# A change to a kernel

A Trainium2 kernel in Tile for eight cores. Each change is traced through the code before it is run; then its result is given, and at the end why.

## The inputs

From the reference program:

~~~python
kernel_name = 'mk_recurrent_d1_jaxref_r8_b58ba0'
_drawn_inputs = setup_float32
def setup_float32(seed: int=0):
    np.random.seed(seed)
    _w = jnp.asarray
    def _L0_attn_setup():
        import jax, jax.numpy as jnp
        import numpy as np
        EMBED_DIM = 256
        NUM_HEADS = 32
        HEAD_DIM = EMBED_DIM // NUM_HEADS
        BATCH = 2
        SEQ_LEN = 256
        key = jax.random.key(0)
        ks = jax.random.split(key, 5)
        scale = 1.0 / np.sqrt(EMBED_DIM)
        x = jax.random.normal(ks[0], (BATCH, SEQ_LEN, EMBED_DIM), dtype=jnp.float32)
        Wq = jax.random.normal(ks[1], (EMBED_DIM, EMBED_DIM), dtype=jnp.float32) * scale
        Wk = jax.random.normal(ks[2], (EMBED_DIM, EMBED_DIM), dtype=jnp.float32) * scale
        Wv = jax.random.normal(ks[3], (EMBED_DIM, EMBED_DIM), dtype=jnp.float32) * scale
        Wo = jax.random.normal(ks[4], (EMBED_DIM, EMBED_DIM), dtype=jnp.float32) * scale
        return {'x': x, 'Wq': Wq, 'Wk': Wk, 'Wv': Wv, 'Wo': Wo}
    _L0_attn_in = _L0_attn_setup()
    def _L0_ffn_setup():
        import jax, jax.numpy as jnp
        import numpy as np
        N_GROUP = 8
        TOPK_GROUP = 3
        TOP_K = 6
        ROUTED_SCALE = 1.0
        key = jax.random.key(0)
        ks = jax.random.split(key, 8)
        B, S, H, I, E = (2, 256, 256, 128, 32)
        SI = 2 * I
        s = 0.02
        return {'hidden_states': jax.random.normal(ks[0], (B, S, H), jnp.float32), 'gate_weight': jax.random.normal(ks[1], (E, H), jnp.float32) * s, 'w1': jax.random.normal(ks[2], (E, I, H), jnp.float32) * s, 'w2': jax.random.normal(ks[3], (E, H, I), jnp.float32) * s, 'w3': jax.random.normal(ks[4], (E, I, H), jnp.float32) * s, 'sw1': jax.random.normal(ks[5], (SI, H), jnp.float32) * s, 'sw2': jax.random.normal(ks[6], (H, SI), jnp.float32) * s, 'sw3': jax.random.normal(ks[7], (SI, H), jnp.float32) * s}
    _L0_ffn_in = _L0_ffn_setup()
    _d = {'L0_attn_x': _L0_attn_in['x'], 'L0_attn_Wq': _L0_attn_in['Wq'], 'L0_attn_Wk': _L0_attn_in['Wk'], 'L0_attn_Wv': _L0_attn_in['Wv'], 'L0_attn_Wo': _L0_attn_in['Wo'], 'L0_ffn_gate_weight': _L0_ffn_in['gate_weight'], 'L0_ffn_w1': _L0_ffn_in['w1'], 'L0_ffn_w2': _L0_ffn_in['w2'], 'L0_ffn_w3': _L0_ffn_in['w3'], 'L0_ffn_sw1': _L0_ffn_in['sw1'], 'L0_ffn_sw2': _L0_ffn_in['sw2'], 'L0_ffn_sw3': _L0_ffn_in['sw3']}
    _x0 = _d['L0_attn_x']
    _d['L0_attn_x'] = jax.random.normal(jax.random.fold_in(jax.random.key(0), 1), (8, 512, 256), dtype=_x0.dtype)
    del _x0
    return _d
def setup_float32(seed=0):
    import zlib
    import numpy as np
    out = dict(_drawn_inputs(seed))
    spreads = {}
    factors = {'L0_attn_Wq': 7.196,
     'L0_attn_Wk': 7.267,
     'L0_attn_Wv': 7.167,
     'L0_attn_Wo': 7.189,
     'L0_ffn_gate_weight': 8.0,
     'L0_ffn_w1': 8.0,
     'L0_ffn_w2': 8.0,
     'L0_ffn_w3': 8.0,
     'L0_ffn_sw1': 7.606,
     'L0_ffn_sw2': 7.551,
     'L0_ffn_sw3': 7.53}
    for name, (base, spread) in spreads.items():
        noise = np.random.default_rng([zlib.crc32(name.encode()), seed]).standard_normal(out[name].shape)
        drawn = base * np.exp(spread * noise) if base else spread * noise
        out[name] = jnp.asarray(drawn.astype(out[name].dtype))
    for name, factor in factors.items():
        out[name] = (out[name] * factor).astype(out[name].dtype)
    return out
def setup_inputs():
    return {k: jnp.asarray(v).astype(jnp.bfloat16) for k, v in setup_float32(0).items()}
~~~

## The kernel

This version passes the check below. Lines that stand in the diff are not repeated here, as marked.

~~~python
import numpy as np
# ... lines 2 to 8 stand in the diff
ALU = mybir.AluOpType
ACT = mybir.ActivationFunctionType
X = mybir.AxisListType.X
GROUPS = [list(range(8))]
ALL = ("core_a", "core_b", "hbm")
# ... lines 14 to 22 stand in the diff
        "L0_attn_Wv": (ALL, None),
# ... lines 24 to 29 stand in the diff
        _body(tc, nc, ins, outs[0])
def _body(tc, nc, ins, out):
    from contextlib import ExitStack
    x_d = ins["L0_attn_x"]
    act = nc.scalar.activation
    ISC = float(1.0 / np.sqrt(8.0))
    V, P_, T = nc.vector, nc.gpsimd, nc.tensor
    with ExitStack() as st:
        sb = st.enter_context(tc.sbuf_pool(name="sb", bufs=1))
        wk = st.enter_context(tc.sbuf_pool(name="wk", bufs=3))
        dr = st.enter_context(tc.tile_pool(name="dr", bufs=1, space=bass.MemoryType.DRAM))
        ps_m = st.enter_context(tc.psum_pool(name="ps_m", bufs=2))
        ps_h = st.enter_context(tc.psum_pool(name="ps_h", bufs=2))
        ps_y = st.enter_context(tc.psum_pool(name="ps_y", bufs=2))
        def S(name, shape, dt=BF):
            return sb.tile(shape, dt, name=name)
        gw = S("gw", [32, 256])
        xb = S("xb", [128, 4, 256])
        w1n = S("w1n", [128, 4, 256])
        w3n = S("w3n", [128, 4, 256])
        w2n = S("w2n", [128, 4, 2, 128])
        wq, wkk, wo = [S(n, [128, 2, 256]) for n in ("wq", "wkk", "wo")]
        sw1, sw3, sw2, wv = [S(n, [32, 256]) for n in ("sw1", "sw3", "sw2", "wv")]
        ones = S("ones", [128, 128])
        ident = S("ident", [128, 128])
        identr = S("identr", [128, 128], F32R)
        zer = S("zer", [128, 256])
        scr = S("scr", [128, 1], F32)
        epst = S("epst", [128, 1], F32)
        wsend = S("wsend", [128, 4, 768])
        wa0 = S("wa0", [128, 8, 512])
        wb0 = S("wb0", [128, 8, 256])
        wall = [None] + [S(f"wall{c}", [128, 8, 768]) for c in range(1, 4)]
# ... lines 63 to 79 stand in the diff
            for e in range(a, b):
                ld(out=w2n[:, e], in_=w2v[:, e])
        def ldk(t, key):
            ld(out=t[:], in_=ins[key].rearrange("(k p) f -> p k f", p=128))
        ldw(ld, 0, 1)
        ldk(wkk, "L0_attn_Wk")
        ldk(wq, "L0_attn_Wq")
        ldw(ld, 1, 2)
# ... lines 88 to 100 stand in the diff
        wps = ps_m.tile([128, 256], F32, name="wps", tag="m")
        def warm(n, wps):
            for _ in range(n):
                T.matmul(wps[:], zer[:, 0:128], zer[:], start=True, stop=True)
        warm(10, wps)
        rr = [0]
        def hp(shape, dt, name):
            rr[0] += 1
            k = rr[0] % 3
            if k == 0:
                return ps_m.tile(shape, dt, name=name, tag="m")
            return ps_h.tile(shape, dt, name=name, tag=("h1", "h3")[k - 1])
        def cp(eng, o, i):
            if eng is nc.scalar:
                eng.copy(out=o, in_=i)
            else:
                eng.tensor_copy(out=o, in_=i)
        def transposes(blocks, dst, eng, name, alloc=None):
            n = len(blocks)
            w = blocks[0].shape[0]
            p = (alloc or hp)([128, n, w], BF, name)
            for q, b in enumerate(blocks):
                T.transpose(p[:, q, :], b, ident[:w, :w])
            cp(eng, dst, p[:])
        def mp(shape, dt, name):
            return ps_m.tile(shape, dt, name=name, tag="m")
        def yp(shape, dt, name):
            return ps_y.tile(shape, dt, name=name, tag="y")
        gT = S("gT", [128, 2, 32])
        xrT = S("xrT", [128, 2, 512])
        for k in range(2):
            transposes([xb[:, j, k * 128 : (k + 1) * 128] for j in range(4)],
                       xrT[:, k, :].rearrange("p (j t) -> p j t", j=4), nc.scalar, f"xrp{k}")
            if k == 0:
                transposes([gw[:, q * 128 : (q + 1) * 128] for q in range(2)], gT[:], nc.scalar, "gTp")
        st6 = S("st6", [128, 4, 6], F32)
        mv = S("mv", [128, 4, 2], F32)
        for j in range(4):
            V.bn_stats(out=st6[:, j, :], in_=xb[:, j, :])
        for j in range(4):
            V.bn_aggr(out=mv[:, j, :], in_=st6[:, j, :])
        rstd = S("rstd", [128, 4], F32)
        std = S("std", [128, 4], F32)
        act(out=std[:], in_=mv[:, :, 1], func=ACT.Sqrt, bias=epst[:])
        def wblocks(c):
# ... lines 146 to 159 stand in the diff
            if c == 5:
                P_.tensor_copy(out=shT[:].rearrange("p q (r i) -> p q r i", r=8),
                               in_=sall[:].rearrange("p r q i -> p q r i"))
        xc = S("xc", [128, 3, 256], F32)
        P_.tensor_tensor(out=xc[:], in0=xb[:, 1:4, :], in1=mv[:, 1:4, 0:1].to_broadcast([128, 3, 256]),
                         op=ALU.subtract)
        b0 = wblocks(0)
        transposes(b0[:4], wsend[:, 0, 0:512].rearrange("p (q i) -> p q i", q=4), nc.vector, "wp0a")
        transposes(b0[4:], wsend[:, 0, 512:768].rearrange("p (q i) -> p q i", q=2), nc.scalar, "wp0b")
        act(out=scr[:], in_=scr[:], func=ACT.Exp)
        wsendout(0)
        wsendout(4)
        lg_ps = hp([128, 5, 32], F32, "lg_ps")
        for k in range(2):
            T.matmul(lg_ps[:, 4, :], ones[:], gT[:, k, :], start=(k == 0), stop=(k == 1))
        for j in range(4):
            for k in range(2):
                T.matmul(lg_ps[:, j, :], xrT[:, k, j * 128 : (j + 1) * 128], gT[:, k, :],
                         start=(k == 0), stop=(k == 1))
        w1_ps = yp([128, 6, 128], BF, "w1_ps")
        for q, b in enumerate(wblocks(1)):
            T.transpose(w1_ps[:, q, :], b, ident[:])
        s_ps = mp([128, 8, 32], BF, "ssp")
        for q in range(8):
# ... lines 184 to 190 stand in the diff
        mg = S("mg", [128, 4, 32], F32)
# ... lines 192 to 239 stand in the diff
        den = S("den", [128, 4], F32)
# ... lines 241 to 278 stand in the diff
            for eb in range(2):
                for k in range(2):
                    T.matmul(M_ps[:, eb, :], G[:, k, eb * 128 : (eb + 1) * 128], wk32[:, k, :],
                             start=(k == 0), stop=(k == 1))
            cp(nc.scalar, M[:], M_ps[:])
        def e_S():
            S_ps = yp([128, 2, 256], F32, "S_ps")
            for eb in range(2):
                for k in range(2):
                    T.matmul(S_ps[:, eb, :], wq32[:, k, eb * 128 : (eb + 1) * 128], M[:, k, :],
                             start=(k == 0), stop=(k == 1))
            V.tensor_reduce(out=smax[:], in_=S_ps[:], axis=X, op=ALU.max)
            V.tensor_scalar(out=smax[:], in0=smax[:], scalar1=-ISC, scalar2=None, op0=ALU.mult)
            att["S"] = S_ps
        def e_exp():
            S_ps = att["S"]
# ... lines 295 to 385 stand in the diff
        def e_wos():
            V.reciprocal(out=zrow[:], in_=zrow[:])
            for eb in range(2):
                V.tensor_scalar(out=wos[:, eb, :], in0=wo[:, eb, :], scalar1=zrow[:, eb : eb + 1],
                                scalar2=None, op0=ALU.mult)
        def e_P():
            P_ps = mp([128, 2, 256], F32, "P_ps")
            for fb in range(2):
                for k in range(2):
                    T.matmul(P_ps[:, fb, :], A[:, k, fb * 128 : (fb + 1) * 128], wos[:, k, :],
                             start=(k == 0), stop=(k == 1))
            cp(nc.scalar, P[:], P_ps[:])
        def e_R():
            R_ps = mp([128, 2, 256], F32, "R_ps")
            for eb in range(2):
                for k in range(2):
                    T.matmul(R_ps[:, eb, :], shT[:, 6 + k, eb * 128 : (eb + 1) * 128], P[:, k, :], start=(k == 0), stop=(k == 1))
            cp(nc.scalar, Rt[:], R_ps[:])
        def e_s(jp):
            s_ps = mp([128, 2, 256], F32, "s_ps")
            for jj in range(2):
                for k in range(2):
                    j = jp * 2 + jj
# ... lines 409 to 454 stand in the diff
~~~

## The check

Each version is built for the chip and then run in the instruction-level simulator with its race detector on. The run must end, and the outputs must be finite and agree with the reference within bounds. A version can fail by a data race, a semaphore race, a deadlock, NaN or inf, wrong values, a read of memory that it has not written, or a refusal by the build. The simulator fills memory that was never written with NaN and refuses most reads of bytes that still belong to an earlier tile. Tile gives a tile its slot at its first write; tiles of one tag take their slots in the order in which the code first writes them, while other ready work may be reordered; a deadlock over slots is found when the kernel is built.

## Change 1, to the kernel above

~~~diff
--- before.py
+++ after.py
@@ -2,7 +2,7 @@
 import concourse.bass as bass
 import concourse.tile as tile
 from concourse import mybir
-from concourse.masks import make_identity
+from concourse.masks import make_identity, make_upper_triangular
 BF = mybir.dt.bfloat16
 F32 = mybir.dt.float32
 F32R = mybir.dt.float32r
@@ -14,9 +14,6 @@
 def input_shard_spec():
     return {
         "L0_attn_x": (ALL, None, None),
-        "L0_ffn_w1": (ALL, None, None),
-        "L0_ffn_w2": (ALL, None, None),
-        "L0_ffn_w3": (ALL, None, None),
         "L0_ffn_sw1": (ALL, None),
         "L0_ffn_sw2": (ALL, None),
         "L0_ffn_sw3": (ALL, None),
@@ -24,6 +21,8 @@
     }
 ENG = mybir.EngineType
 NTANH = 3
+NDIRECT = 4
+CAP = 128
 def kernel(tc: tile.TileContext, ins: dict, outs: list) -> None:
     nc = tc.nc
     with tc.manual_schedule(engines={ENG.PE, ENG.Activation, ENG.DVE, ENG.Pool, ENG.SP}):
@@ -63,17 +62,17 @@
         ssend = S("ssend", [128, 8, 32])
         sall = S("sall", [128, 8, 8, 32])
         shT = S("shT", [128, 8, 256])
-        cebc = S("cebc", [128, 32, 512])
         s_sb = S("s_sb", [128, 4, 256])
-        pieces = [(0, 2), (2, 1), (3, 1)]
+        pieces = [(0, 2), (2, 2)]
         osb = [S(f"osb{i}", [128, n, 256]) for i, (j0, n) in enumerate(pieces)]
         oall = [S(f"oall{i}", [128, 8, n, 256]) for i, (j0, n) in enumerate(pieces)]
+        pid = nc.sync.partition_id()
         ld = nc.sync.dma_start
         nc.scalar.dma_start(out=gw[:], in_=ins["L0_ffn_gate_weight"][:, :])
         ld(out=xb[:], in_=x_d[0, :, :].rearrange("(p j) e -> p j e", j=4))
-        w1v = ins["L0_ffn_w1"].rearrange("e i h -> i e h")
-        w3v = ins["L0_ffn_w3"].rearrange("e i h -> i e h")
-        w2v = ins["L0_ffn_w2"].rearrange("e (k p) i -> p e k i", p=128)
+        w1v = ins["L0_ffn_w1"].rearrange("(c r) i h -> i r c h", r=8)[:, bass.ds(pid, 1)].rearrange("i r c h -> i (r c) h")
+        w3v = ins["L0_ffn_w3"].rearrange("(c r) i h -> i r c h", r=8)[:, bass.ds(pid, 1)].rearrange("i r c h -> i (r c) h")
+        w2v = ins["L0_ffn_w2"].rearrange("(c r) (k p) i -> p r c k i", r=8, p=128)[:, bass.ds(pid, 1)].rearrange("p r c k i -> p (r c) k i")
         def ldw(ld, a, b):
             ld(out=w1n[:, a:b], in_=w1v[:, a:b])
             ld(out=w3n[:, a:b], in_=w3v[:, a:b])
@@ -88,13 +87,17 @@
         ldw(ld, 2, 4)
         ldk(wo, "L0_attn_Wo")
         cc = st.enter_context(tc.collective(
-            replica_groups=GROUPS, shared_outs=[w[:] for w in [wa0, wb0, sall] + wall[1:] + oall], sems=10))
+            replica_groups=GROUPS, shared_outs=[w[:] for w in [wa0, wb0, sall] + wall[1:] + oall], sems=16))
         V.memset(zer[:], 0.0)
         V.memset(scr[:], 1.0)
         V.memset(ones[:], 1.0)
         V.memset(epst[:], 1e-5)
         act(out=scr[:], in_=scr[:], func=ACT.Sqrt)
         make_identity(nc, ident[:])
+        tri = S("tri", [128, 128])
+        make_upper_triangular(nc, tri[:], diag=False)
+        iota = S("iota", [128, 2, 128])
+        P_.iota(iota[:], pattern=[[1, 256]], base=0, channel_multiplier=0, allow_small_or_imprecise_dtypes=True)
         P_.tensor_copy(out=identr[:], in_=ident[:])
         for t, key in ((sw1, "L0_ffn_sw1"), (sw3, "L0_ffn_sw3"), (sw2, "L0_ffn_sw2"), (wv, "L0_attn_Wv")):
             nc.gpsimd.dma_start(out=t[:], in_=ins[key][:, :])
@@ -146,14 +149,17 @@
             b = [w1n[:, c, k * 128 : (k + 1) * 128] for k in range(2)]
             b += [w3n[:, c, k * 128 : (k + 1) * 128] for k in range(2)]
             return b + [w2n[:, c, k, :] for k in range(2)]
-        def weights(c, eng, alloc=None):
-            transposes(wblocks(c), wsend[:, c, :].rearrange("p (q i) -> p q i", q=6), eng, f"wp{c}", alloc)
+        def weights(c, eng, alloc=None, q0=0):
+            transposes(wblocks(c)[q0:], wsend[:, c, q0 * 128 :].rearrange("p (q i) -> p q i", i=128), eng, f"wp{c}", alloc)
         winc = [None] * 6
         def wsendout(c):
             dst, src = {0: (wa0, wsend[:, 0, 0:512]), 4: (wb0, wsend[:, 0, 512:768]),
                         5: (sall, ssend[:].rearrange("p q i -> p (q i)"))}.get(c) or (wall[c], wsend[:, c, :])
             d = dst[:].rearrange("p r q i -> p r (q i)") if c == 5 else dst[:]
             winc[c] = cc.remote_dma_broadcast_einops(d, src, remote_sem=cc.sems[c], repeat="R p f -> S p R f")
+        def wsendpart(a, b):
+            return cc.remote_dma_broadcast_einops(wall[1][:, :, a:b], wsend[:, 1, a:b], remote_sem=cc.sems[1],
+                                                  repeat="R p f -> S p R f")
         def wwait(c):
             dst = {0: wa0, 4: wb0, 5: sall}.get(c) or wall[c]
             cc.wait_inc(cc.sems[c], winc[c], acquire=[dst[:]])
@@ -184,7 +190,7 @@
             src = (sw1, sw3, sw2, wv)[q // 2]
             T.transpose(s_ps[:, q, :], src[:, (q % 2) * 128 : (q % 2 + 1) * 128], ident[:32, :32])
         wps2 = yp([128, 256], F32, "wps2")
-        warm(18, wps2)
+        warm(4, wps2)
         V.reciprocal(out=rstd[:], in_=std[:])
         nmr = S("nmr", [128, 4], F32)
         V.scalar_tensor_tensor(out=nmr[:], in0=mv[:, :, 0], scalar=-1.0, in1=rstd[:], op0=ALU.mult, op1=ALU.mult)
@@ -192,48 +198,68 @@
         V.tensor_tensor(out=mg[:], in0=lg_ps[:, 4:5, :].to_broadcast([128, 4, 32]),
                         in1=mv[:, :, 0:1].to_broadcast([128, 4, 32]), op=ALU.mult)
         xnr = S("xnr", [128, 4, 256], F32R)
+        xnb = S("xnb", [128, 4, 256])
         xnT = S("xnT", [128, 2, 512])
         P_.tensor_tensor(out=xnr[:, 1:4, :], in0=xc[:], in1=rstd[:, 1:4].unsqueeze(2).to_broadcast([128, 3, 256]),
                          op=ALU.mult)
         wq32 = S("wq32", [128, 2, 256], F32R)
         wk32 = S("wk32", [128, 2, 256], F32R)
-        P_.tensor_copy(out=wk32[:], in_=wkk[:])
-        P_.tensor_copy(out=wq32[:], in_=wq[:])
+        def e_xnb(j):
+            V.tensor_scalar(out=xnb[:, j, :], in0=xb[:, j, :], scalar1=rstd[:, j : j + 1],
+                            scalar2=nmr[:, j : j + 1], op0=ALU.mult, op1=ALU.add)
         L = S("L", [128, 4, 32], F32)
         V.tensor_tensor(out=L[:], in0=lg_ps[:, 0:4, :], in1=mg[:], op=ALU.subtract)
+        e_xnb(0)
         gm = S("gm", [128, 4, 8], F32)
         V.tensor_reduce(out=gm[:].rearrange("p j g -> p (j g)"),
                         in_=L[:].rearrange("p j (g q) -> p (j g) q", q=4), axis=X, op=ALU.max)
+        e_xnb(1)
         g8 = S("g8", [128, 4, 8], F32)
         for j in range(4):
             V.max(out=g8[:, j, :], in_=gm[:, j, :])
         ex = S("ex", [128, 4, 32], F32)
+        msk = S("msk", [128, 4, 8])
+        V.tensor_tensor(out=msk[:], in0=gm[:], in1=g8[:, :, 2:3].to_broadcast([128, 4, 8]), op=ALU.is_ge)
         nb = S("nb", [128, 4], F32)
         V.scalar_tensor_tensor(out=nb[:], in0=g8[:, :, 0], scalar=-1.0, in1=rstd[:], op0=ALU.mult, op1=ALU.mult)
         zz = S("zz", [128, 4], F32)
-        def xnr_act(j):
-            act(out=xnr[:, j, :], in_=xb[:, j, :], func=ACT.Identity, bias=nmr[:, j : j + 1], scale=rstd[:, j : j + 1])
-        xnr_act(0)
+        rank_ps = mp([128, 4, 8], F32, "rank_ps")
+        T.matmul(rank_ps[:].rearrange("p j g -> p (j g)"), tri[:], msk[:].rearrange("p j g -> p (j g)"),
+                 start=True, stop=False, skip_group_check=True)
+        for j in (1, 3):
+            T.matmul(rank_ps[:, j, :], ones[:], msk[:, j - 1, :], start=False, stop=True, skip_group_check=True)
+        act(out=xnr[:, 0, :], in_=xb[:, 0, :], func=ACT.Identity, bias=nmr[:, 0:1], scale=rstd[:, 0:1])
         for j in range(4):
             act(out=ex[:, j, :], in_=L[:, j, :], func=ACT.Exp, bias=nb[:, j : j + 1], scale=rstd[:, j : j + 1],
                 accum_out=zz[:, j : j + 1])
         ind = S("ind", [128, 4, 8], F32)
         V.tensor_tensor(out=ind[:], in0=gm[:], in1=g8[:, :, 2:3].to_broadcast([128, 4, 8]), op=ALU.is_lt)
+        e_xnb(2)
         ml = S("ml", [128, 4, 32], F32)
         V.scalar_tensor_tensor(
             out=ml[:].rearrange("p j (g q) -> p (j g) q", q=4),
             in0=ind[:].rearrange("p j g -> p (j g)").unsqueeze(2).to_broadcast([128, 32, 4]),
             scalar=-1e30, in1=L[:].rearrange("p j (g q) -> p (j g) q", q=4), op0=ALU.mult, op1=ALU.add)
+        e_xnb(3)
+        pos = S("pos", [128, 4, 8], F32)
+        V.scalar_tensor_tensor(out=pos[:], in0=ind[:], scalar=1000.0, in1=rank_ps[:], op0=ALU.mult, op1=ALU.add)
         m8 = S("m8", [128, 4, 8], F32)
         for j in range(4):
             V.max(out=m8[:, j, :], in_=ml[:, j, :])
+        Gt = S("Gt", [128, 4, 8, 128])
+        def onehot(eng, out, j, g, ch=0):
+            eng.tensor_scalar(out=out, in0=iota[:, ch, :], scalar1=pos[:, j, g : g + 1], scalar2=None, op0=ALU.is_equal)
+        def onehots(g):
+            for j in range(4):
+                onehot(P_, Gt[:, j, g, :], j, g)
+        for g in range(2):
+            for j in range(2):
+                onehot(V, Gt[:, j, g, :], j, g)
         sel = S("sel", [128, 4, 32], F32)
         V.tensor_tensor(out=sel[:], in0=ml[:], in1=m8[:, :, 5:6].to_broadcast([128, 4, 32]), op=ALU.is_ge)
-        for k in range(2):
-            xp = hp([128, 4, 128], F32R, f"xnp{k}")
-            for j in range(4):
-                T.transpose(xp[:, j, :], xnr[:, j, k * 128 : (k + 1) * 128], identr[:])
-            cp((nc.vector, nc.scalar)[k], xnT[:, k, :].rearrange("p (j t) -> p j t", j=4), xp[:])
+        for g in range(2):
+            for j in range(2, 4):
+                onehot(V, Gt[:, j, g, :], j, g)
         V.tensor_tensor(out=sel[:], in0=sel[:], in1=ex[:], op=ALU.mult)
         ss = S("ss", [128, 4], F32)
         V.tensor_reduce(out=ss[:], in_=sel[:], axis=X, op=ALU.add)
@@ -241,38 +267,70 @@
         V.scalar_tensor_tensor(out=den[:], in0=zz[:], scalar=1e-20, in1=ss[:], op0=ALU.mult, op1=ALU.add)
         V.reciprocal(out=den[:], in_=den[:])
         comb = S("comb", [128, 4, 32])
-        V.tensor_tensor(out=comb[:].rearrange("p j (c r) -> p j r c", r=8),
-                        in0=sel[:].rearrange("p j (r c) -> p j r c", c=4),
-                        in1=den[:].unsqueeze(2).unsqueeze(3).to_broadcast([128, 4, 8, 4]), op=ALU.mult)
+        V.tensor_tensor(out=comb[:], in0=sel[:], in1=den[:].unsqueeze(2).to_broadcast([128, 4, 32]), op=ALU.mult)
+        onehots(2)
+        P_.tensor_copy(out=wk32[:], in_=wkk[:])
+        onehots(3)
+        P_.tensor_copy(out=wq32[:], in_=wq[:])
         cp(nc.vector, wsend[:, 1, :].rearrange("p (q i) -> p q i", q=6), w1_ps[:])
         wsendout(1)
+        for g in range(4, 8):
+            onehots(g)
         G = S("G", [128, 2, 256], F32R)
+        xg = S("xg", [128, 16, 2, 128])
+        Sg = S("Sg", [128, 8, 512])
+        csl = S("csl", [128, 64])
+        cT = S("cT", [64, 128])
+        ce_d = dr.tile([64, 128], BF, name="ce_d")
+        cebc = S("cebc", [128, 64, 128])
+        def gather(ps, half, onehot_of):
+            for k in range(2):
+                for jj in range(2):
+                    T.matmul(ps[:, k, :], xnb[:, half * 2 + jj, k * 128 : (k + 1) * 128], onehot_of(jj),
+                             start=(jj == 0), stop=(jj == 1))
+        def prep_x(half, gs, eng=None, alloc=None):
+            n = len(gs)
+            ps = (alloc or mp)([128, n, 2, 128], F32, "xg_ps")
+            for i, g in enumerate(gs):
+                gather(ps[:, i], half, lambda jj: Gt[:, half * 2 + jj, g, :])
+            cp(eng or nc.scalar, xg[:, half * 8 + gs[0] : half * 8 + gs[0] + n], ps[:])
+        def prep_S(g, eng=None):
+            ps = mp([128, 4, 128], BF, "S_ps")
+            for j in range(4):
+                T.transpose(ps[:, j, :], Gt[:, j, g, :], ident[:])
+            cp(eng or nc.scalar, Sg[:, g, :].rearrange("p (j t) -> p j t", j=4), ps[:])
+        def e_ce():
+            ps = mp([128, 2, 8, 4], F32, "csl_ps")
+            for half in range(2):
+                for g in range(8):
+                    for jj in range(2):
+                        j = half * 2 + jj
+                        T.matmul(ps[:, half, g, :], Gt[:, j, g, :], comb[:, j, 4 * g : 4 * g + 4],
+                                 start=(jj == 0), stop=(jj == 1))
+            V.tensor_copy(out=csl[:], in_=ps[:].rearrange("p a g q -> p (a g q)"))
+            cT_ps = mp([64, 128], BF, "cT_ps")
+            T.transpose(cT_ps[:], csl[:], ident[:])
+            V.tensor_copy(out=cT[:], in_=cT_ps[:])
+            ld(out=ce_d[:], in_=cT[:])
+            for lo, hi in ((8, 16), (16, 32), (40, 64)):
+                ld(out=cebc[:, lo:hi, :], in_=ce_d[lo:hi, :].partition_broadcast(128))
+        prep_x(0, [0, 1], alloc=hp)
+        xnT_ps = hp([128, 2, 4, 128], BF, "xnT_ps")
+        for k in range(2):
+            for j in range(4):
+                T.transpose(xnT_ps[:, k, j, :], xnb[:, j, k * 128 : (k + 1) * 128], ident[:])
         cp(nc.scalar, ssend[:], s_ps[:])
         G_ps = yp([128, 2, 256], F32, "G_ps")
         for eb in range(2):
             for j in range(4):
                 T.matmul(G_ps[:, eb, :], xnr[:, j, eb * 128 : (eb + 1) * 128], xnr[:, j, :],
                          start=(j == 0), stop=(j == 3))
+        cp(nc.scalar, G[:], G_ps[:])
+        cp(nc.scalar, xnT[:].rearrange("p k (j t) -> p k j t", j=4), xnT_ps[:])
         M = S("M", [128, 2, 256], F32R)
         A = S("A", [128, 2, 256])
         smax = S("smax", [128, 2], F32)
         zrow = S("zrow", [128, 2], F32)
-        cT = S("cT", [32, 4, 128])
-        ce_d = dr.tile([32, 512], BF, name="ce_d")
-        def e_ce():
-            cT_ps = mp([32, 4, 128], BF, "cT_ps")
-            for j in range(4):
-                T.transpose(cT_ps[:, j, :], comb[:, j, :], ident[:])
-            V.tensor_copy(out=cT[:], in_=cT_ps[:])
-            ld(out=ce_d[:], in_=cT[:].rearrange("e j t -> e (j t)"))
-            for lo, hi in ((8, 12), (12, 20)):
-                ld(out=cebc[:, lo:hi, 0:256], in_=ce_d[lo:hi, 0:256].partition_broadcast(128))
-        def e_ce0b():
-            nc.gpsimd.dma_start(out=cebc[:, 20:32, 0:256], in_=ce_d[20:32, 0:256].partition_broadcast(128))
-        def e_ce1():
-            for lo in (0, 16):
-                nc.gpsimd.dma_start(out=cebc[:, lo : lo + 16, 256:512],
-                                    in_=ce_d[lo : lo + 16, 256:512].partition_broadcast(128))
         att = {}
         def e_M():
             M_ps = yp([128, 2, 256], F32, "M_ps")
@@ -295,91 +353,154 @@
             for eb in range(2):
                 act(out=A[:, eb, :], in_=S_ps[:, eb, :], func=ACT.Exp, bias=smax[:, eb : eb + 1], scale=ISC,
                     accum_out=zrow[:, eb : eb + 1])
-        def ce_pe(step):
-            n = 2 * step
-            cps = mp([128, 2, 256], F32, "cps")
-            for q in range(2):
-                for j in range(2):
-                    T.matmul(cps[:, q, j * 128 : (j + 1) * 128],
-                             comb[:, j, n + q : n + q + 1].to_broadcast([128, 128]), ident[:], start=True, stop=True)
-            act(out=cebc[:, n : n + 2, 0:256], in_=cps[:], func=ACT.Copy, scale=0.5 if step < NTANH else 1.0)
         SH = -1
-        def units(piece, step):
-            if step == SH:
+        def units(g):
+            if g == SH:
                 return [([shT[:, k, q * 128 : (q + 1) * 128] for k in range(2)],
                          [shT[:, 2 + k, q * 128 : (q + 1) * 128] for k in range(2)],
-                         shT[:, 4 + q, :]) for q in range(2)], None
-            per = 2 if pieces[piece][1] == 2 else 4
-            n0 = step * per
+                         shT[:, 4 + q, :]) for q in range(2)]
+            c, kk = divmod(g, 2)
+            u, w2, o = (wa0, wb0, 0) if c == 0 else (wall[c], wall[c], 512)
             r = []
-            for n in range(n0, n0 + per):
-                w = wall[n // 8][:, n % 8, :] if n >= 8 else wa0[:, n, :]
-                r.append(([w[:, k * 128 : (k + 1) * 128] for k in range(2)],
-                          [w[:, 256 + k * 128 : 256 + (k + 1) * 128] for k in range(2)],
-                          w[:, 512:768] if n >= 8 else wb0[:, n, :]))
-            return r, n0
-        def front(piece, step):
-            j0, nt = pieces[piece]
-            t0, nk = j0 * 128, nt * 128
-            us, n0 = units(piece, step)
+            for q in range(4):
+                e = kk * 4 + q
+                r.append(([u[:, e, k * 128 : (k + 1) * 128] for k in range(2)],
+                          [u[:, e, 256 + k * 128 : 256 + (k + 1) * 128] for k in range(2)],
+                          w2[:, e, o : o + 256]))
+            return r
+        def weigh(g, half, onehot_of, scale):
+            ps = mp([128, 4, 128], F32, "cb_ps")
+            for q in range(4):
+                for jj in range(2):
+                    j = half * 2 + jj
+                    T.matmul(ps[:, q, :], comb[:, j, 4 * g + q : 4 * g + q + 1].to_broadcast([128, 128]),
+                             onehot_of(jj), start=(jj == 0), stop=(jj == 1))
+            cb = wk.tile([128, 4, 128], BF, name="cb", tag="cb")
+            act(out=cb[:], in_=ps[:], func=ACT.Copy, scale=scale)
+            return cb[:]
+        def hidden(g, rhs, nk, cbc_of, tanh=False, mid=()):
+            us = units(g)
             nu = len(us)
             h1 = ps_h.tile([128, nu, nk], F32, name="h1", tag="h1")
             h3 = ps_h.tile([128, nu, nk], F32, name="h3", tag="h3")
             for q, (a, b, _) in enumerate(us):
                 for k in range(2):
-                    T.matmul(h1[:, q, :], a[k], xnT[:, k, t0 : t0 + nk], start=(k == 0), stop=(k == 1))
+                    T.matmul(h1[:, q, :], a[k], rhs[k], start=(k == 0), stop=(k == 1))
             for q, (a, b, _) in enumerate(us):
                 for k in range(2):
-                    T.matmul(h3[:, q, :], b[k], xnT[:, k, t0 : t0 + nk], start=(k == 0), stop=(k == 1))
-            g = wk.tile([128, nu, nk], BF, name="g", tag="g")
+                    T.matmul(h3[:, q, :], b[k], rhs[k], start=(k == 0), stop=(k == 1))
+            gt = wk.tile([128, nu, nk], BF, name="g", tag="g")
             h = wk.tile([128, nu, nk], BF, name="h", tag="h")
-            tanh = piece == 0 and 0 <= step < NTANH
             if tanh:
                 th = wk.tile([128, nu, nk], F32, name="th", tag="th")
                 act(out=th[:], in_=h1[:], func=ACT.Tanh, scale=0.5)
+                V.scalar_tensor_tensor(out=gt[:], in0=th[:], scalar=1.0, in1=h1[:], op0=ALU.add, op1=ALU.mult)
             else:
-                act(out=g[:], in_=h1[:], func=ACT.Silu)
-            for f in mid.get((piece, step), []):
+                act(out=gt[:], in_=h1[:], func=ACT.Silu)
+            cbc = cbc_of()
+            for f in mid:
                 f()
-            if n0 is None:
-                V.tensor_tensor(out=h[:], in0=h3[:], in1=g[:], op=ALU.mult)
-            else:
-                u = wk.tile([128, nu, nk], BF, name="u", tag="u")
-                V.tensor_tensor(out=u[:], in0=h3[:], in1=cebc[:, n0 : n0 + nu, t0 : t0 + nk], op=ALU.mult)
-                if tanh:
-                    V.scalar_tensor_tensor(out=g[:], in0=th[:], scalar=1.0, in1=h1[:], op0=ALU.add, op1=ALU.mult)
-                V.tensor_tensor(out=h[:], in0=u[:], in1=g[:], op=ALU.mult)
+            if cbc is None:
+                V.tensor_tensor(out=h[:], in0=h3[:], in1=gt[:], op=ALU.mult)
+                return h
+            u = wk.tile([128, nu, nk], BF, name="u", tag="u")
+            V.tensor_tensor(out=u[:], in0=h3[:], in1=cbc, op=ALU.mult)
+            V.tensor_tensor(out=h[:], in0=u[:], in1=gt[:], op=ALU.mult)
             return h
-        ys = [None] * 3
-        A0 = list(range(16))
-        orders = [A0[:13] + [SH] + A0[13:], [0, 1, 2, SH, 3, 4, 5, 6, 7], [0, 1, 2, 3, 4, 5, 6, 7, SH]]
-        oinc = [None] * 3
-        def back(piece, step, h):
-            us, _ = units(piece, step)
-            nt = pieces[piece][1]
-            first, lst = step == orders[piece][0], step == orders[piece][-1]
+        ys = [None, None]
+        steps = ([(0, 0), (1, 0), (0, 1), (1, 1)] + [(g, 0) for g in range(2, 8)] + [(SH, 0)]
+                 + [(g, 1) for g in range(2, 8)] + [(SH, 1)])
+        def front(i):
+            g, half = steps[i]
+            if g == SH:
+                return hidden(g, [xnT[:, k, half * 256 : half * 256 + 256] for k in range(2)], 256, lambda: None)
+            def cbc_of():
+                if i < NDIRECT:
+                    return weigh(g, half, lambda jj: Gt[:, half * 2 + jj, g, :], 0.5 if i < NTANH else 1.0)
+                r0 = (half * 8 + g) * 4
+                return cebc[:, r0 : r0 + 4, :]
+            return hidden(g, [xg[:, half * 8 + g, k, :] for k in range(2)], 128, cbc_of, tanh=i < NTANH,
+                          mid=mids.get(i, []))
+        def reduce(g, h):
+            yg_ps = mp([128, 256], F32, "yg_ps")
+            us = units(g)
+            for q in range(4):
+                T.matmul(yg_ps[:], h[:, q, :], us[q][2], start=(q == 0), stop=(q == 3))
+            yg = wk.tile([128, 256], BF, name="yg", tag="yg")
+            cp(nc.scalar, yg[:], yg_ps[:])
+            return yg
+        def scatter(half, yg, slots):
+            first = ys[half] is None
             if first:
-                ys[piece] = ps_y.tile([128, nt, 256], F32, name="y", tag="y")
-            for q in range(len(us)):
-                for jj in range(nt):
-                    T.matmul(ys[piece][:, jj, :], h[:, q, jj * 128 : (jj + 1) * 128], us[q][2],
-                             start=(first and q == 0 and jj == 0),
-                             stop=(lst and q == len(us) - 1), skip_group_check=True)
-        parts = [[(0, 128)], [(0, 128)], [(0, 64), (64, 128)]]
-        osem = [6, 7, 8]
-        def finish(piece):
-            j0, nt = pieces[piece]
+                ys[half] = yp([128, 2, 256], F32, "y")
+            for jj in range(2):
+                T.matmul(ys[half][:, jj, :], slots(jj), yg[:], start=(first and jj == 0), stop=False,
+                         skip_group_check=True)
+        def back(i, h):
+            g, half = steps[i]
+            if g != SH:
+                pend_s.append((i, reduce(g, h)))
+                return
+            us = units(g)
+            for q in range(2):
+                for jj in range(2):
+                    T.matmul(ys[half][:, jj, :], h[:, q, jj * 128 : (jj + 1) * 128], us[q][2], start=False, stop=False,
+                             skip_group_check=True)
+        def pop_s():
+            i, yg = pend_s.pop(0)
+            g, half = steps[i]
+            scatter(half, yg, lambda jj: Sg[:, g, (half * 2 + jj) * 128 : (half * 2 + jj + 1) * 128])
+        I32 = mybir.dt.int32
+        ov = S("ov", [128, 4, 8], F32)
+        ovm = S("ovm", [128, 1], F32)
+        ovb = S("ovb", [128, 1])
+        flag = S("flag", [1, 1], I32)
+        def e_flag():
+            V.scalar_tensor_tensor(out=ov[:], in0=ind[:], scalar=-2000.0, in1=pos[:], op0=ALU.mult, op1=ALU.add)
+            V.tensor_reduce(out=ovm[:], in_=ov[:].rearrange("p j g -> p (j g)"), axis=X, op=ALU.max)
+            V.tensor_scalar(out=ovb[:], in0=ovm[:], scalar1=CAP - 0.5, scalar2=None, op0=ALU.is_ge)
+            ps = mp([1, 1], F32, "flag_ps")
+            T.matmul(ps[:], ovb[:], ones[:, 0:1], start=True, stop=True)
+            V.tensor_copy(out=flag[:], in_=ps[:])
+        def e_load():
+            att["flag"] = nc.values_load(flag[0:1, 0:1], engines=[ENG.PE, ENG.Activation, ENG.DVE, ENG.Pool],
+                                         min_val=0, max_val=128)
+        def e_rest():
+            with tc.If(att["flag"] > 0):
+                for half in range(2):
+                    for g in range(8):
+                        G1 = wk.tile([128, 2, 128], BF, name="G1", tag="G1")
+                        for jj in range(2):
+                            onehot(V, G1[:, jj, :], half * 2 + jj, g, 1)
+                        ps = mp([128, 2, 128], F32, "xg1_ps")
+                        gather(ps, half, lambda jj: G1[:, jj, :])
+                        x1 = wk.tile([128, 2, 128], BF, name="x1", tag="x1")
+                        cp(nc.scalar, x1[:], ps[:])
+                        s1_ps = mp([128, 2, 128], BF, "s1_ps")
+                        for jj in range(2):
+                            T.transpose(s1_ps[:, jj, :], G1[:, jj, :], ident[:])
+                        s1 = wk.tile([128, 2, 128], BF, name="s1", tag="s1")
+                        cp(nc.scalar, s1[:], s1_ps[:])
+                        h = hidden(g, [x1[:, k, :] for k in range(2)], 128,
+                                   lambda: weigh(g, half, lambda jj: G1[:, jj, :], 1.0))
+                        scatter(half, reduce(g, h), lambda jj: s1[:, jj, :])
+        parts = [[(slice(0, 128), slice(0, 2))],
+                 [(slice(32 * q, 32 * q + 32), jj) for jj in range(2) for q in range(4)]]
+        osem = [6, 7]
+        oinc = [None, None]
+        def finish(half):
+            j0, nt = pieces[half]
             gl = wk.tile([128, nt, 256], BF, name="gl", tag="gl")
-            act(out=gl[:], in_=ys[piece][:], func=ACT.Silu)
+            act(out=gl[:], in_=ys[half][:], func=ACT.Silu)
             z = wk.tile([128, nt, 256], BF, name="z", tag="z")
-            eng = V if piece == 2 else P_
+            eng = V if half else P_
             eng.tensor_tensor(out=z[:], in0=gl[:], in1=s_sb[:, j0 : j0 + nt, :], op=ALU.mult)
-            eng.tensor_tensor(out=osb[piece][:], in0=z[:], in1=xb[:, j0 : j0 + nt, :], op=ALU.add)
-            oinc[piece] = []
-            for i, (a, b) in enumerate(parts[piece]):
-                oinc[piece].append(cc.remote_dma_broadcast_einops(
-                    oall[piece][a:b], osb[piece][a:b], remote_sem=cc.sems[osem[piece] + i],
-                    repeat="R p a f -> S p R a f"))
+            eng.tensor_tensor(out=osb[half][:], in0=z[:], in1=xb[:, j0 : j0 + nt, :], op=ALU.add)
+            oinc[half] = []
+            for i, (p, jj) in enumerate(parts[half]):
+                pat = "R p f -> S p R f" if isinstance(jj, int) else "R p a f -> S p R a f"
+                oinc[half].append(cc.remote_dma_broadcast_einops(
+                    oall[half][p, :, jj], osb[half][p, jj], remote_sem=cc.sems[osem[half] + i], repeat=pat))
         wos = S("wos", [128, 2, 256])
         P = S("P", [128, 2, 256])
         Rt = S("Rt", [128, 2, 256])
@@ -409,46 +530,53 @@
                     T.matmul(s_ps[:, jj, :], xnT[:, k, j * 128 : (j + 1) * 128], Rt[:, k, :],
                              start=(k == 0), stop=(k == 1))
             cp(nc.scalar, s_sb[:, jp * 2 : jp * 2 + 2, :], s_ps[:])
-        cp(nc.scalar, G[:], G_ps[:])
+        def send(c):
+            weights(c, nc.scalar, mp)
+            wsendout(c)
         wwait(0)
         wwait(4)
-        mid = {(0, 0): [lambda: ce_pe(0), e_ce], (0, 1): [lambda: wsendout(5)]}
+        mids = {1: [e_S]}
         hooks = {
-            0: [e_M, lambda: ce_pe(1)],
-            1: [e_S, lambda: ce_pe(2)],
-            2: [e_exp, lambda: ce_pe(3), lambda: wwait(1)],
-            3: [lambda: weights(2, nc.scalar, mp), lambda: wsendout(2), e_ce0b, e_wos],
-            5: [e_P],
-            6: [lambda: weights(3, nc.scalar, mp), lambda: wsendout(3)],
-            7: [e_ce1, lambda: wwait(2)],
-            8: [lambda: wwait(5), lambda: wwait(3)],
-            13: [e_R],
-            14: [lambda: e_s(0)],
-            15: [lambda: e_s(1)],
+            0: [e_M, lambda: prep_x(1, [0, 1]), lambda: prep_S(0)],
+            1: [e_ce, lambda: prep_S(1)],
+            2: [e_exp, lambda: prep_x(0, [2, 3])],
+            3: [lambda: send(2), e_wos, lambda: prep_S(2), lambda: wwait(1)],
+            4: [lambda: prep_S(3), lambda: prep_x(0, [4, 5])],
+            5: [e_P, lambda: send(3), lambda: wsendout(5), lambda: prep_S(4), lambda: wwait(2)],
+            6: [lambda: prep_S(5), lambda: prep_x(0, [6, 7])],
+            7: [lambda: prep_S(6), e_flag, lambda: wwait(3)],
+            8: [lambda: prep_S(7)],
+            9: [lambda: wwait(5), lambda: prep_x(1, [2, 3]), e_load],
+            10: [e_R],
+            11: [lambda: e_s(0), lambda: prep_x(1, [4, 5])],
+            12: [lambda: e_s(1)],
+            13: [lambda: prep_x(1, [6, 7])],
         }
-        pend, done = [], []
-        def pop():
-            piece, step, h = pend.pop(0)
-            back(piece, step, h)
-            if step == orders[piece][-1]:
-                done.append(piece)
-        for piece in range(3):
-            for step in orders[piece]:
-                h = front(piece, step)
-                if done:
-                    finish(done.pop())
-                pend.append((piece, step, h))
-                keep = 2 if (piece, step) == (2, 6) or (piece < 2 and step == SH) else 1
-                while len(pend) > keep:
-                    pop()
-                if piece == 0:
-                    for f in hooks.get(step, []):
-                        f()
-        while pend:
-            pop()
-        finish(done.pop())
-        ov = out.rearrange("r (p j) e -> p r j e", j=4)
-        for i, (j0, nt) in enumerate(pieces):
-            for q, (a, b) in enumerate(parts[i]):
-                cc.wait_inc(cc.sems[osem[i] + q], oinc[i][q], acquire=[oall[i][a:b]])
-                ld(out=ov[a:b, :, j0 : j0 + nt, :], in_=oall[i][a:b])
+        pend_b, pend_s = [], []
+        for i in range(len(steps)):
+            h = front(i)
+            if i == 13:
+                finish(0)
+            for f in hooks.get(i, []):
+                f()
+            if pend_s:
+                pop_s()
+            if pend_b:
+                back(*pend_b.pop(0))
+            pend_b.append((i, h))
+            if i == 12:
+                e_rest()
+        while pend_s or pend_b:
+            if pend_b:
+                back(*pend_b.pop(0))
+            while pend_s:
+                pop_s()
+        finish(1)
+        ov_ = out.rearrange("r (p j) e -> p r j e", j=4)
+        n = 0
+        for half, (j0, nt) in enumerate(pieces):
+            for i, (p, jj) in enumerate(parts[half]):
+                cc.wait_inc(cc.sems[osem[half] + i], oinc[half][i], acquire=[oall[half][p, :, jj]])
+                js = j0 + jj if isinstance(jj, int) else slice(j0, j0 + nt)
+                (nc.scalar if n % 2 else nc.sync).dma_start(out=ov_[p, :, js], in_=oall[half][p, :, jj])
+                n += 1
~~~

### Trace

1. Hunks in diff order.
 - Import of `make_upper_triangular`; routed-weight shard entries dropped; `NDIRECT = 4`, `CAP = 128`.
 - `cebc` moves and becomes [128,64,128]; `pieces` becomes two halves; `pid` is added; weight views slice experts by `pid`.
 - `sems` goes 10→16; `tri` and `iota` are new.
 - `weights` gains `q0`; `wsendpart` is defined; warm goes 18→4.
 - Routing: `xnb`, `msk`, `rank_ps` (tag m), `pos`, one-hots `Gt`, unpermuted `comb`, `xg`, `Sg`, `csl`, `cT`, `ce_d`.
 - Expert steps: `hidden`, `weigh`, `reduce`, `scatter`; overflow branch `e_flag`/`e_load`/`e_rest`.
 - `finish` with nine output parts, new hooks and the final loop.

2. Do the weights still match their experts? `"(c r) i h -> i r c h"` with r=8 and `bass.ds(pid, 1)` gives core r experts 8c+r. After broadcast, `wall[c][:, r]` is expert 8c+r. `units(g)` takes `c, kk = divmod(g, 2)` and `e = kk*4+q`, so the expert is 8c+4kk+q = 4g+q. For g=0 that is 0..3, for g=5 it is 20..23, for g=7 it is 28..31. `comb[:, j, 4*g+q]` is now in natural order. Both sides agree. `pid` lives on sync, and every `ldw(ld, ...)` uses sync.

3. Is the rank right? `tri` as stationary gives the sum over k<m of the mask: an exclusive prefix inside each 128-token tile. Tiles 1 and 3 add `ones` times `msk[:, j-1]`, so ranks run over a 256-token half. The first matmul has `start=True` over all 32 columns. The Trainium skill's PSUM page says a later matmul without `first_mm` adds where the bit is set, so the adds land on columns 8..15 and 24..31. `pos` adds 1000 for unselected groups, which matches no iota value. Iota reaches 255, exact in bf16.

4. Are all one-hots written? Vector writes g=0,1 for j 0..3 in two pairs of loops. Pool writes g=2..7 through `onehots`. All 32 blocks of `Gt` have a writer before `e_ce` in hook 1. Pool touches only SBUF here.

5. Gather: `xnb` [tokens, d] stationary, one-hot moving, output [d, slots]. `prep_x` with two groups is 2·2·128·4 = 2048 bytes, one bank. Writers against reads of `xg`: (0,[0,1]) before the loop; (1,[0,1]) in hook 0, read at step 2; (0,[2,3]) in hook 2, read at step 4; [4,5] in hook 4 for step 6; [6,7] in hook 6 for step 8; half 1 in hooks 9, 11, 13 for steps 11, 13, 15. Each is ahead of its reader.

6. `Sg`: a step's scatter is popped two trips later, after the hooks. Step 0 pops at i=2, with `prep_S(0)` in hook 0. Step 4 (g=2) pops at 6, prepared in hook 3. Step 9 (g=7) pops at 11, prepared in hook 8. Half 1 reuses the same g rows. No read precedes its write.

7. `cebc`: `r0 = (half*8+g)*4`. `csl` flattens (a g q) to the same index. The loads fill 8..32 and 40..64. Steps 4..9 read 8..31; steps 11..16 read 40..63. Rows 0..7 and 32..39 belong to the first four steps, which use `weigh`, so they are never read.
 Scales: steps 0..2 use tanh and 0.5, step 3 uses Silu and 1.0. Those pair correctly.

8. Remote weights: g=2 begins at step 4, `wwait(1)` in hook 3. c=2 begins at step 6, `wwait(2)` in hook 5 after `send(2)` in hook 3. c=3 begins at step 8, `wwait(3)` in hook 7 after `send(3)` in hook 5. `shT` is read at step 10 and later, `wwait(5)` in hook 9. Each core sends before its matching wait, so no cross-core cycle appears. Output semaphores are 6 and 7..14, all below 16 and used once each.

9. Do the PSUM slots cycle? Banks: m 2, h1 2, h3 2, y 2, total 8. Tag m early: `lg_ps` and `ssp` are live when `rank_ps` arrives; `lg_ps` is last read by the `L` subtraction, which stands before `msk` on Vector, so its slot frees. `ssp` is read by the `ssend` copy, before the next `mp`.
 Tag y: `w1_ps`, `wps2`, `G_ps`, `M_ps`, `S_ps`, y0, y1. `w1_ps` is copied before G. y0's first write at i=2 needs M's slot, free after hook 0. y1's first write (step 2, popped at i=4) needs S's, free after `e_exp` in hook 2. Closed.

10. Accumulation in `ys`: the first scatter uses `start=True` at jj=0 only; jj=1 shares the 2 KiB bank, finds cleared bits and overwrites. Shared steps use `start=False` and come later. No matmul sets stop; the skill says that flag has no observable effect on hardware, and `skip_group_check=True` is given.
 Half 0 is complete at i=11 (scatter of step 9, back of step 10), the branch runs at the end of i=12, and `finish(0)` reads at 13. At the end `back(17)` and the scatter of 16 precede `finish(1)`. `s_sb` is filled by hooks 11 and 12.

11. The overflow branch. `ov` is the rank for selected tokens and about −1000 otherwise, so the flag counts partitions whose maximum rank is at least 128. Expected load is 256·3/8 = 96 per group and half, so it may or may not be taken. `onehot(..., 1)` covers slots 128..255, so the two passes hold 256 slots, every token.
 Inside, could rotating wk tiles cycle on a tile held outside? At i=12 `pend_b` holds `h` of step 12 and `pend_s` holds `yg` of step 11. Each tag has three slots, leaving two to recycle if slots come from whichever is free. A strict round robin would reach the held slot on the third allocation. Slots are handed out from a free pool, so two remain in turn. How the branch is scheduled in manual mode is not visible; this stays a residual risk.

12. Space grows, so a sum is worthwhile, in KiB per partition: inputs and constants about 15; `wsend` 6; `wa0`, `wb0`, `wall` 48; `ssend`, `sall`, `shT` 8.5; `cebc` 16; `s_sb`, `osb`, `oall` 20; `xrT`, `xc`, `xnr`, `xnb`, `xnT`, `wq32`, `wk32` 17; `Gt`, `xg`, `Sg` 24; G, M, A, wos, P, Rt 8; small routing tiles with `tri` and `iota` about 5; wk tags g, h, u, th, cb, yg, G1, x1, s1, gl, z about 30. Total is near 198, against roughly 208 usable by the skill's SBUF page. It fits.

13. Outputs: half 0 is one part, half 1 is eight 32-partition parts per jj. Each transfer has its own semaphore, and `acquire` names exactly the slice that the following DMA reads; alternating scalar and sync touches disjoint output rows and columns.

14. Forecast: no certain fault was found. The riskiest new access is the branch's accumulation into `ys[half]`, closed by `e_rest()` at i=12 standing after half 0's last matmul and before `finish(0)` at i=13, with both tiles started at i=2 and i=4. The remaining doubt is the conditional block's slot handling; a pass is the likelier result.

Verdict before the run: it passes the check (chance of passing: 73 in 100).

### Result

The version deadlocked.

~~~text
concourse.bass_interp.DeadlockException: Deadlock detected!
Tile h_1147 (needed by I-1112, BassTileConditionalBlock from kernel.py::469) is waiting for a slot of tag 'h' (without tag= or offset=, a tile's tag is its name) of pool 'wk' (bufs=3); only 1 of that tag's slots is held (by h_1094), but this control-flow block can't start until as many are free as its body uses.
If the tiles on a line above must be live at the same time, raise bufs= for their tag or give some of them another tag.
Core 0, ins I-2059, InstMatmult from kernel.py::388 deadlocked waiting for instruction I-1112, BassTileConditionalBlock from kernel.py::469 to start in instruction I-2059
Core 0, ins I-2059, InstMatmult from kernel.py::388 deadlocked waiting for instruction I-2015, InstMatmult from kernel.py::388 to start in instruction I-2059
Core 0, ins I-2060, InstMatmult from kernel.py::388 deadlocked waiting for instruction I-2059, InstMatmult from kernel.py::388 to start in instruction I-2060
Core 0, ins I-2063, InstMatmult from kernel.py::388 deadlocked waiting for instruction I-2060, InstMatmult from /op
~~~

## Trying a fix

The message says the block at kernel.py::469, `with tc.If(att["flag"] > 0):`, needs as many free slots of tag 'h' in pool 'wk' as its body uses. The body calls `hidden` 16 times, so it can use all three, and h_1094 holds one. The loop sets this off: at i=12 `pend_b.append((i, h))` precedes `e_rest()`, while `back` reads that `h` at i=13, after the block. I-1112 awaits a reader queued behind it; I-2059 and I-2060, `h1` matmuls of line 388, wait behind the block. The message's end is cut. Step 11 saw the held tile but took two slots as enough. The same slip holds for `yg` of step 11 in `pend_s`. One repair is to finish both queues before the block; draining there cures both tags and adds no space.

~~~diff
--- before.py
+++ after.py
@@ -566,4 +566,9 @@
             pend_b.append((i, h))
             if i == 12:
+                while pend_s or pend_b:
+                    while pend_s:
+                        pop_s()
+                    if pend_b:
+                        back(*pend_b.pop(0))
                 e_rest()
         while pend_s or pend_b:
~~~

The drain scatters step 11, reduces step 12 and scatters it, so no `h` or `yg` stays held; `Sg` for groups 2 and 3 is ready. Tags 'm', 'h1', 'h3', 'g', 'u' and 'cb' have no later reader of an earlier tile, and the body allocates nothing of tag 'y'. Both queues refill from i=13, and the final drain still empties them. Space is unchanged. What stays open is a fault behind the deadlock: the branch's registers, unstopped accumulation groups or a race. Chance of passing: 80 in 100.

The patched version passed the check.

The pass confirms that no `h` or `yg` is held when the block starts, but it does not show that the branch was taken; the patched version was not run on a chip. The patch cures the fault. It moves the scatter of step 11 and the `reduce` and `scatter` of step 12 ahead of the block; before, the code placed them after it, behind a later `front`. No run tested `yg` alone, and that h_1094 belongs to step 12 is inferred from the loop.

## Why change 1 failed

The rule is the message's own: a control-flow block starts only when each tag that its body allocates from has as many free slots as its body uses. Demand is met at entry, not trip by trip. Before the change there was no `tc.If`; an `h` left pending across a trip was harmless, because the `back` that released it could run while a later tile waited for its slot.

On a chip. The build stops while the instructions are being ordered, so no program exists and nothing reaches a chip.

The trace in hindsight. Step 11 went wrong. It asked the right question and counted one held `h`, then closed with "Slots are handed out from a free pool, so two remain in turn". That assumed that two slots could recycle inside the branch as in straight-line code. A Tile `If` is scheduled as one discrete unit, with nothing outside interleaved. The step's closing doubt about scheduling named the place but not the cycle.

Step 14 used the placement of `e_rest()` at i=12 as the line that closes the risk; for accumulation order that holds, yet the same placement left `h` pending. In the patched version the call stays at i=12, after both queues are emptied.

Step 13 also miscounts: `parts[1]` has eight 32-partition parts in all, four for each `jj`. The semaphores 7 to 14 of step 8 fit that count, and the slip has no part in the deadlock.

To carry over. When a `tc.If` body allocates tiles from rotating pools, count the slots of each tag it uses against those free at entry, and look for a tile of the same tag made before the block and still used after it.
